# A change to a kernel

A Trainium2 kernel in Tile. Each change is traced through the code before it is run; then its result is given, and at the end why.

## The inputs

From the reference program:

~~~python
kernel_name = 'mk_perceiver_d1_seqx_r2_819b60'
~~~

The reference program's inputs, by name, type and shape:

~~~text
x: float32 [4, 128, 2048]
pos_BxS: int32 [4, 128]
ctx_1024: float32 [4, 2048, 512]
L0_xattn_attn_read_w: float32 [512, 3, 4]
L0_xattn_attn_read_g: float32 [1536]
L0_xattn_attn_read_b: float32 [1536]
L0_xattn_qkv_w: float32 [3, 512, 512]
L0_xattn_attn_wod_w: float32 [520, 512]
L0_xattn_attn_wab_w: float32 [112, 512]
L0_xattn_attn_wab_b: float32 [112]
L0_xattn_attn_du_w: float32 [512, 8]
L0_xattn_attn_du_b: float32 [512]
L0_xattn_mlp_read_w: float32 [512, 2, 4]
L0_xattn_mlp_read_g: float32 [1024]
L0_xattn_mlp_read_b: float32 [1024]
L0_xattn_mlp_wod_w: float32 [520, 2048]
L0_xattn_mlp_wab_w: float32 [112, 2048]
L0_xattn_mlp_wab_b: float32 [112]
L0_xattn_mlp_du_w: float32 [512, 8]
L0_xattn_mlp_du_b: float32 [512]
L0_attn_scales_q: float32 [16, 4096]
L0_attn_scales_k: float32 [16, 1024]
L0_attn_scales_v: float32 [16, 1024]
L0_attn_scales_o: float32 [32, 2048]
L0_attn_qw_q: int32 [2048, 4096]
L0_attn_qw_k: int32 [2048, 1024]
L0_attn_qw_v: int32 [2048, 1024]
L0_attn_qw_o: int32 [4096, 2048]
L0_ffn_base_w: float32 [2048, 2048]
L0_ffn_base_b: float32 [2048]
L0_ffn_A: float32 [64, 2048]
L0_ffn_B: float32 [16, 2048, 64]
L0_ffn_router_w: float32 [16, 2048]
~~~

## The kernel

This version passes the check below. Parts that the changes do not touch are left out, as marked.

~~~python
import collections
import functools
import heapq
import itertools
import math
import operator
from contextlib import ExitStack, contextmanager
import numpy as np
import concourse.bass as bass
import concourse.tile as tile
from concourse import mybir
from concourse.masks import make_causal_mask, make_identity
# ... lines 13 to 19 left out
P = 128
B, S = 4, 128
T = B * S
# ... lines 23 to 36 left out
OUT_LATE = 0.3
EAGER_LAST = 1.0
OUT_AT, OUT_SPAN = 4.3, 1.5
CHAIN, CHAIN_MAX = 0.1, 1.0
ORD2 = "pvsg"
BWQ = 6
SPANS = ((0.35, 0.8), (0.05, 0.75))
BU = 6
BA = 2
NSC = 5
LAST = 0
LN3 = (0, 0.25, 0.5, 0.7)
LD = 0.4
BEFORE = 2
NW3 = 4
NS3 = 8
AHEAD_3 = 5
FIRST_W, FIRST_AT = 1, 2.0
BX, BW, BS2, BSL = 12, 8, 11, 5
ORD1 = ("tensor", "vector", "scalar", "gpsimd")
TV = ()
MIX_P = (1, 3)
SWITCH = 0.2
TILES = 3.0
TAB_A = (True, False)
# ... lines 62 to 67 stand in the diff
    "base13": -477, "base14": 9, "base15": -96, "base16": 1, "base19": -5, "base2": -665, "base20": -64,
    "base22": 17, "base23": -26, "base24": -125, "base25": 45, "base26": 70, "base27": -436, "base28": 53,
    "base30": -225, "base31": -44, "base32": -3, "base34": 73, "base35": -163, "base4": 30, "base5": -455,
    "base6": 382, "base7": 131, "base8": 18, "base9": 30, "bn0": 447, "bn1": -286, "bn2": -65, "bn3": 123,
    "bn3_0": 37, "bn3_1": -40, "bn3_10": -546, "bn3_11": 17, "bn3_12": 5, "bn3_13": 18, "bn3_14": 6,
    "bn3_15": 10, "bn3_16": -26, "bn3_17": 65, "bn3_18": -473, "bn3_2": 80, "bn3_20": -38, "bn3_21": -229,
    "bn3_22": 31, "bn3_24": -14, "bn3_25": -9, "bn3_26": -60, "bn3_27": 33, "bn3_28": -94, "bn3_29": -26,
    "bn3_3": -327, "bn3_30": 3, "bn3_31": -12, "bn3_4": -1, "bn3_5": 49, "bn3_6": -443, "bn3_7": 137,
    "bn3_8": -470, "bn3_9": -194, "bn4": 1846, "bn5": -481, "bn6": -11, "conv0": 30, "conv1": 92, "conv2": 235,
    "conv3": 211, "conv4": -236, "conv5": -1301, "decay0": 55, "decay1": 51, "decay10": -1040, "decay11": -715,
    "decay12": -156, "decay13": 4, "decay14": -185, "decay15": 25, "decay2": -16, "decay3": -625, "decay4": 121,
    "decay5": 16, "decay6": -159, "decay7": -43, "decay8": -688, "decay9": -52, "diag0": -206, "diag1": -5,
    "diag10": -419, "diag11": -209, "diag2": -69, "diag3": -146, "diag5": 40, "diag6": -71, "diag7": -123,
    "diag9": 2, "divide0": 18, "divide1": 16, "divide10": 76, "divide12": 8, "divide13": 177, "divide14": 122,
    "divide15": 11, "divide2": -1, "divide3": -91, "divide5": 125, "divide6": -29, "divide7": 66, "divide8": 19,
    "divide9": 25, "early0": -42, "early1": -62, "early10": 193, "early11": 88, "early12": 194, "early13": 143,
    "early14": -21, "early15": 253, "early16": -145, "early17": 37, "early18": 131, "early19": 124,
    "early2": 34, "early20": 104, "early21": 120, "early22": 34, "early23": 37, "early24": -3, "early25": -13,
    "early26": -452, "early3": -135, "early4": -75, "early5": -154, "early6": -52, "early7": 4, "early8": 42,
    "early9": 95, "enter0": -499, "enter10": -271, "enter11": -260, "enter12": 69, "enter13": 55, "enter14": 71,
    "enter15": -7, "enter16": -120, "enter17": -176, "enter18": -355, "enter19": -4, "enter2": -468,
    "enter20": -184, "enter21": 188, "enter22": 31, "enter23": -180, "enter24": -1267, "enter25": -399,
    "enter26": 25, "enter27": -2, "enter28": -31, "enter29": -103, "enter3": -510, "enter30": -92,
    "enter31": 112, "enter3_0": 78, "enter3_1": 131, "enter3_2": 8, "enter3_3": -543, "enter3_4": 1213,
# ... lines 92 to 176 left out
    "bn3_": 10, "conv": 20, "decay": -5, "decay12": -3, "divide": 110, "enter10": -160, "gated19": -3,
    "gated31": 10, "mix": 75, "mix10": -3, "mix14": -3, "mix15": -80, "mix3": -10, "mix5": -10, "mix6": -20,
    "out_m1": 10, "parts": -160, "parts10": 80, "product10": -3, "product5": -160, "rope2": -40,
    "rows": 160, "scores0": 160, "scores1": 40, "scores2": 40, "select": -5, "select3": 80, "split": -10,
    "spread": -15, "spread20": -40, "spread8": 20, "stat": 120, "stat2": -40, "turn1_": 20, "turn1_10": 40,
    "turn1_3": -10, "turn2_4": 320, "turn3_14": -160, "turn4_0": -10, "turn4_2": 160, "turn4_6": -3,
    "turn5": 20, "values4": -320, "vend": -40, "z2": 320,
}
ZD = (2,)
E, RK = 16, 64
TWO_PI_1 = 6.28125
TWO_PI_2 = float(np.float32(0.0019340515136718750))
TWO_PI_3 = float(np.float32(2 * math.pi - TWO_PI_1 - 0.0019340515136718750))
MAGIC = 12582912.0
PI_IN = float(np.nextafter(np.float32(math.pi), np.float32(0)))
MASKED = -1e30
ROOT_1, ROOT_2 = 32.0 ** -0.25, 128.0 ** -0.25
class Plan:
    TIME = {
        "dma": (0.4, 3.6), "swap": (0.7, 3.6), "block": (0.457, 0.43), "evict_v": (0.662, 0.85),
        "evict_s": (0.575, 0.77), "add": (1.26, 1.38), "reduce": (0.6, 0.72), "exp": (0.575, 0.62), "exps": (2.3, 2.5), "divides": (1.2, 1.36),
        "root": (0.2, 0.26), "divide": (0.3, 0.46), "scores": (1.12, 1.3), "turn": (0.46, 0.6),
        "values": (0.89, 1.1), "half": (0.233, 0.43), "less_v": (0.39, 0.58), "less_s": (0.34, 0.53), "lessadd": (0.70, 0.84), "copy": (0.5, 0.65), "low": (0.61, 0.75),
        "copy_w": (0.85, 1.0), "low_w": (1.0, 1.2),
# ... lines 201 to 214 stand in the diff
            self.last_block = len(self.ops)
        self.ops.append(o)
        return o
    def either(self, sum_, scale, add):
        add.out = sum_.out
        sum_.twins, scale.twins, add.twins = (scale, add), (sum_,), (sum_,)
        scale.add = add
        return sum_
    def run(self):
        free = dict.fromkeys("pvsgS", 0.0)
        room, order, ready = self.room, {id(o): i for i, o in enumerate(self.ops)}, {e: [] for e in free}
        events, now, n = [], 0.0, 0
        for o in self.ops:
            if not o.needs:
                ready[o.engine].append(o)
        while n < len(self.ops):
            moved = False
            for e, todo in ready.items():
                if free[e] > now + 1e-9:
                    continue
                best = None
                for o in todo:
                    if o.add and (free["v"] - now + 0.66 * sum(bool(x.twins) for x in ready["v"]) + 0.19 + TURN
                                  < max(0.77, free["g"] - now + 1.26 * (self.adds - 0.5)) + 1.38):
                        continue
                    if o.at <= now + 1e-9 and (o.takes is None or room[o.takes] > 0):
                        late = min(max(o.chain.end - now - o.time[1], 0.0), CHAIN_MAX) if o.chain else 0.0
                        cost = o.rank + CHAIN * late, order[id(o)]
                        if best is None or cost < least:
                            best, least = o, cost
# ... lines 245 to 250 stand in the diff
                    for o in best.twins:
                        n, o.needs = n + 1, -1
                        if o in ready[o.engine]:
                            ready[o.engine].remove(o)
                if best.add:
                    self.adds += 1
                elif e == "g" and best.twins:
                    self.adds -= 1
                    best.twins[0].end = now + best.time[1]
                if best.takes:
                    room[best.takes] -= 1
                free[e], best.end = now + best.time[0], now + best.time[1]
                heapq.heappush(events, (free[e], n, None))
                heapq.heappush(events, (now + best.time[1], n, best))
            if moved:
                continue
            assert events, "nothing can start"
            now, _, done = heapq.heappop(events)
            if done is None:
# ... lines 270 to 275 stand in the diff
                o.needs -= 1
                o.at = max(o.at, now)
                if o.needs == 0:
                    ready[o.engine].append(o)
class Recorded(Exception):
    pass
class Deferred:
    ENGINES = ("tensor", "vector", "scalar", "gpsimd", "sync")
    class Call:
        __slots__ = (
            "engine", "name", "args", "kwargs", "rank", "index", "needs", "out", "soon", "at", "end", "uses", "cost",
            "lock", "part", "group", "part_of",
        )
    class Engine:
        def __init__(self, owner, name):
            self.owner, self.name = owner, name
        def __getattr__(self, what):
            real = getattr(getattr(self.owner.nc, self.name), what)
            if not self.owner.on or what == "engine":
                return real
            return lambda *a, **k: self.owner.add(self.name, what, a, k)
    def __init__(self, tc, plan):
        self.tc, self.nc, self.on, self.plan = tc, tc.nc, False, plan
        self.calls, self.part, self.history, self.tiles, self.names = [], 0, {}, [], {}
        self.group, self.shift = None, 0
        self.phase, self.table, self.entered, self.masks = [], None, None, {}
        for e in self.ENGINES:
            setattr(self, e, Deferred.Engine(self, e))
    @contextmanager
    def step(self, group, by):
        before, self.group, self.shift = (self.group, self.shift), group, by
        yield
        self.group, self.shift = before
# ... lines 309 to 315 stand in the diff
    def where(self, ap):
        dims = list(ap.ap)
        step = dims[0][0]
        p0, f0 = divmod(ap.offset, step)
        key = (f0, tuple(map(tuple, dims[1:])))
        m = self.masks.get(key)
        if m is None:
            m = 1
            for stride, count in reversed(dims[1:]):
                if stride == 1 and m == 1:
                    m = (1 << count) - 1
                elif stride:
                    m = functools.reduce(operator.or_, (m << stride * j for j in range(count)))
            m <<= f0
            self.masks[key] = m
        return p0, p0 + dims[0][1], m
    def add(self, engine, name, args, kwargs):
        c = Deferred.Call()
        c.engine, c.name, c.args, c.kwargs, c.index, c.part = engine, name, args, kwargs, len(self.calls), self.part
        self.calls.append(c)
        c.group = self.group
        if self.plan:
            return
        c.rank, c.out, c.soon, c.at, c.end, c.uses = c.index * 1.000001 - self.shift, [], [], 0.0, None, []
        aps = [(k, a) for k, a in list(enumerate(args)) + list(kwargs.items()) if isinstance(a, bass.AP)]
        writes = [a for k, a in aps if k in (0, "out", "accum_out")]
        reads = [a for k, a in aps if k not in (0, "out", "accum_out")]
        if name == "matmul" and not kwargs.get("start", True):
            reads.append(writes[0])
        needs = {}
        for write, ap in [(False, a) for a in reads] + [(True, a) for a in writes]:
            if ap.space == bass.MemoryType.DRAM:
                continue
            p0, p1, m = self.where(ap) if ap.space == bass.MemoryType.SB else (0, P, 1)
            past = self.history.setdefault(ap.tensor.name, [])
            for o, w, q0, q1, n in past:
                if (write or w) and o is not c and q0 < p1 and p0 < q1 and m & n:
                    needs[id(o)] = o
            if write:
                past[:] = [h for h in past if not (p0 <= h[2] and h[3] <= p1 and h[4] | m == m)]
            past.append((c, write, p0, p1, m))
            t = self.names.get(ap.tensor.name)
            if t is not None:
                if t not in c.uses:
                    c.uses.append(t)
                    self.tiles[t][2] += 1
        if engine == "scalar":
            kind = self.table_of(name, args)
            if kind and kind != self.table:
                for o in self.phase:
                    needs[id(o)] = o
                self.phase, self.table, self.entered = [], kind, c
            if kind:
                if self.entered is not c:
                    needs[id(self.entered)] = self.entered
                self.phase.append(c)
        c.needs = list(needs.values())
# ... lines 373 to 380 left out
    def price(self, c, reads, writes):
# ... lines 382 to 385 left out
        psum = any(a.space == bass.MemoryType.PSUM for a in reads + writes)
        big = [a for a in reads if size(a) >= 16]
        few = sum(1 for a in reads if size(a) == 1 and wide > 1)
        if c.engine == "tensor":
# ... lines 390 to 392 left out
            elif reads[0].dtype == F32R:
# ... lines 394 to 396 left out
            c.part_of = reads[0].shape[0] < P or writes[0].shape[0] < P
# ... lines 398 to 400 left out
        if c.engine == "sync":
            kb = size(writes[0]) * (writes[0].shape[0] if writes[0].space != bass.MemoryType.DRAM else 128) * 4e-3
            return (0.33 + max(0.0, kb / 300.0 - 0.33), kb / 300.0 + 2.0), False
        if c.engine == "gpsimd":
# ... lines 405 to 411 left out
        if c.engine == "scalar":
# ... lines 413 to 430 left out
    def issue(self, order):
        self.on, self.part = False, self.part + 1
        if not self.plan:
            return
        kinds = {getattr(self.nc, e).engine for e in order}
        calls, self.calls = self.calls, self.calls[:0]
        base = self.plan[2][self.part - 1]
        with self.tc.manual_schedule(engines=kinds) if kinds else ExitStack():
            for i in self.plan[0][self.part - 1]:
                c = calls[i - base]
                getattr(getattr(self.nc, c.engine), c.name)(*c.args, **c.kwargs)
    def solve(self):
# ... lines 443 to 446 left out
        place, queue, room = [0] * len(self.tiles), {}, {}
        tag_of, users, held = [t[0] for t in self.tiles], [t[2] for t in self.tiles], set()
        for tag, bufs, _ in self.tiles:
            room.setdefault(tag, collections.deque(range(bufs)))
        for c in sorted(calls, key=lambda c: c.rank):
            for n in c.uses:
                if n not in held:
                    held.add(n)
                    queue.setdefault(tag_of[n], collections.deque()).append(n)
        held.clear()
        for c in calls:
            for o in c.needs:
                (o.soon if o.engine == c.engine == "tensor" else o.out).append(c)
            c.needs = len(c.needs)
            if not c.needs:
                todo[c.engine].append(c)
        free = dict.fromkeys(self.ENGINES, 0.0)
        now, done, events, port, wants, tick, part = 0.0, 0, [], 0.0, None, itertools.count(1), 0
        same, part_of = None, False
        while done < len(calls):
            moved = False
            for e, ready in todo.items():
                if free[e] > now + 1e-9:
                    continue
                best, last = None, same if e == "tensor" else ()
                for c in ready:
                    rank = c.rank - (1e6 if c.group == last else 0)
                    if c.at > now + 1e-9 or c.part > part or best is not None and rank >= least:
                        continue
                    if all(n in held or room[tag_of[n]] and queue[tag_of[n]][0] == n for n in c.uses):
                        best, least = c, rank
                if best is None:
                    continue
                if best.lock:
                    if port > now + 1e-9:
                        wants = e
                        heapq.heappush(events, (port, -next(tick), None))
                        continue
                    if wants not in (None, e):
                        wants = None
                        heapq.heappush(events, (now + 1e-3, -next(tick), None))
                        continue
                    wants, port = None, now + best.cost[0]
                ready.remove(best)
                order[part].append(best.index)
                done, moved, left[part] = done + 1, True, left[part] - 1
                if not left[part]:
                    part += 1
                for n in best.uses:
                    if n not in held:
                        held.add(n)
                        place[n] = room[tag_of[n]].popleft()
                        queue[tag_of[n]].popleft()
                turn = 0.0
                if e == "tensor":
                    turn = SWITCH if best.part_of != part_of else 0.0
                    same, part_of = best.group, best.part_of
                free[e], best.end = now + best.cost[0] + turn, now + best.cost[1] + turn
                heapq.heappush(events, (free[e], 2 * next(tick), best))
                heapq.heappush(events, (best.end, 2 * next(tick) + 1, best))
# ... lines 507 to 512 left out
            for n in c.uses if k % 2 else ():
                users[n] -= 1
                if not users[n]:
                    room[tag_of[n]].append(place[n])
            for o in c.out if k % 2 else c.soon:
                o.needs -= 1
                o.at = max(o.at, now)
                if not o.needs:
                    todo[o.engine].append(o)
        raise Recorded((order, place, base), now)
class Ring:
    def __init__(self, nc, pool, bufs):
        self.nc, self.pool, self.bufs = nc, pool, bufs
    def tile(self, shape, dtype, tag, name, bufs=None):
        return self.nc.tile(self.pool, shape, dtype, tag, name, bufs or self.bufs)
@with_exitstack
def tile_kernel(ctx: ExitStack, tc: tile.TileContext, io: dict, plan):
    nc = Deferred(tc, plan)
    PSUM = bass.MemoryType.PSUM
    const = ctx.enter_context(tc.tile_pool(name="const", bufs=1))
    big = ctx.enter_context(tc.tile_pool(name="big", bufs=1))
    def over(ap, n):
        return ap.unsqueeze(1).to_broadcast([ap.shape[0], n, ap.shape[1]])
    def heads(ap):
        return ap.rearrange("p (h k) -> p h k", k=P)
    def param(name, shape):
        t = const.tile(shape, F32, tag=name, name=name)
# ... lines 540 to 542 left out
    def ahead(step):
# ... lines 544 to 546 left out
        by = AHEAD_BY.get(f"{step}{n}", AHEAD_BY.get(step, 0))
        return tc.high_priority(by) if by else ExitStack()
    def in_order(names):
        kinds = {"p": nc.tensor, "v": nc.vector, "s": nc.scalar, "g": nc.gpsimd}
        return tc.manual_schedule(engines={kinds[n].engine for n in names}) if names else ExitStack()
    TMPS = {"acc": 3, "kT": 2, "qT": 3, "v": 2, "soft": 2, "softT": 2, "swap": 2, "scaled": NSC}
# ... lines 553 to 572 left out
    R = big.tile([P, KT, T], F32, tag="R", name="R")
# ... lines 574 to 584 left out
    def rstd(pool, var):
        r = pool.tile(list(var.shape), F32, tag="rstd", name="rstd", bufs=6)
        nc.gpsimd.tensor_scalar(r, var, 1e-5, None, ALU.add)
        nc.gpsimd.tensor_tensor(r, r, minus_half[:, : r.shape[1]], ALU.pow)
# ... lines 589 to 593 left out
    class Norm:
# ... lines 595 to 597 left out
        def enter(self, b):
            stats = self.tiny.tile([P, HT, 6], F32, tag="stats", name="stats")
            tok = []
            for t in range(HT):
                with ahead("bn3_"):
# ... lines 603 to 608 left out
                    tok.append(tp)
            with ahead("root3_"):
                mv = self.tiny.tile([P, 2], F32, tag="mv", name="mv")
                nc.vector.bn_aggr(mv, stats.rearrange("p t s -> p (t s)"))
                rs = rstd(self.tiny, mv[:, 1:2])
                nm = self.tiny.tile([P, 1], F32, tag="nmr", name="nmr")
                nc.vector.scalar_tensor_tensor(nm, mv[:, 0:1], -1.0, rs, ALU.mult, ALU.mult)
            with ahead("enter3_"):
                self.z[b] = z = [self.tile() for _ in range(HT)]
                for t in range(HT):
                    if self.grouped:
                        dst = z[t].rearrange("p (i c k) -> p c i k", c=C, k=32)
                        src = tok[t].rearrange("p (c i k) -> p c i k", c=C, k=32)
                    else:
                        dst, src = z[t], tok[t]
                    if t in ZD:
                        nc.vector.tensor_scalar(dst, src, rs, nm, ALU.mult, ALU.add)
                    else:
                        nc.scalar.activation(dst, src, AF.Identity, scale=rs, bias=nm)
        def leave(self, b):
            z = self.z.pop(b)
            bs = slice(b * S, (b + 1) * S)
            for q in range(HT):
                with ahead("turn4_"):
                    tp = self.ps_out()
                    for i in range(4):
                        src = z[q][:, i * P : (i + 1) * P] if self.grouped else z[i][:, q * P : (q + 1) * P]
# ... lines 636 to 642 stand in the diff
        nc.on = True
        hold = Ring(nc, one.enter_context(tc.tile_pool(name="hold", bufs=1)), 1)
        par = one.enter_context(tc.tile_pool(name="par", bufs=1))
        ring = Ring(nc, one.enter_context(tc.tile_pool(name="ring", bufs=1)), 1)
        keep = Ring(nc, one.enter_context(tc.tile_pool(name="keep", bufs=1)), 1)
        tiny = Ring(nc, one.enter_context(tc.tile_pool(name="tiny", bufs=1)), 6)
        early = ExitStack()
        pre = Ring(nc, early.enter_context(tc.tile_pool(name="pre", bufs=1, side="right")), 1)
        temp = [pre, BS2]
        HS = T // 2
        TB = 64
        ALL = slice(None)
        def half(hf):
            return slice(hf * HS, (hf + 1) * HS)
        def slots(pool, tag, bufs, shape, dt=F32):
            return pool.tile(list(shape), dt, tag=tag, name=tag, bufs=bufs)
        def shared(shape, dt=F32):
            return slots(keep, "Y", 8, shape, dt)
        def wt(shape=(P, T), dt=F32):
            return slots(temp[0], "s2", temp[1], shape, dt)
        def short(shape, dt=F32):
            return slots(pre, "X", BX, shape, dt)
        def heavy(shape):
            return slots(ring, "W", BW, shape, F32R)
        def param1(name, shape, pool=par):
            t = pool.tile(shape, F32, tag=name, name=name)
# ... lines 669 to 672 left out
        def at(pair, *index):
# ... lines 674 to 678 left out
        def parts(w, shape, tile_of, on):
            hi, lo = (tile_of([P, 2 * T])[:, : w.shape[1]] for _ in range(2))
# ... lines 681 to 683 left out
            return tuple(a.rearrange("p (a b) -> p a b", b=shape[-1]) for a in (hi, lo))
        def weight(src, shape, tile_of, on):
            return parts(fetch(src, math.prod(shape)), shape, tile_of, on)
# ... lines 687 to 735 left out
        class Read:
# ... lines 737 to 767 left out
            def stat(self):
                mv = tiny.tile([P, 2, 2], F32, tag="mv2", name="mv2")
                tok = []
                with ahead("stat"):
                    for b in range(2):
# ... lines 773 to 782 left out
                        tok.append(tp)
# ... lines 784 to 815 left out
        def diagonals(name, n_out, o):
            out = []
            for t2 in range(2):
# ... lines 819 to 826 left out
                out.append(d)
# ... lines 828 to 849 left out
        def spread_1(r):
# ... lines 851 to 855 left out
            for f in range(2):
# ... lines 857 to 865 left out
                out.append(t)
# ... lines 867 to 887 left out
        class Project:
            def __init__(self, hf, o, read):
                self.hf, self.o, self.read = hf, o, read
            def product(self):
# ... lines 892 to 894 left out
                for j2 in range(2):
                    with ahead("product"):
                        pq = ps_p()
                        for k in range(HT):
                            w = w_qkv[o][k // 2]
                            if o == 2:
                                three(
                                    pq, at(y, ALL, k, slice(j2 * S, (j2 + 1) * S)), at(w, ALL, k % 2),
# ... lines 903 to 907 left out
                        for i in range(2):
                            j = 2 * j2 + i
                            for k in range(HT):
                                w = w_qkv[o][k // 2]
                                three(
                                    pq[:, half(i)], at(w, ALL, k % 2, slice(j * P, (j + 1) * P)),
                                    at(y, ALL, k), k == 0, k == HT - 1,
# ... lines 915 to 917 left out
                    self.raw.append(raw)
# ... lines 919 to 984 left out
        class Write:
# ... lines 986 to 1013 left out
            def select(self):
                rows = [(self.sp, 0), (self.sp, 1), (self.sp, 2), (self.ab, 3)], [(self.rec, c) for c in range(3)]
                self.tables = []
                for n, srcs in enumerate(rows):
                    with ahead("select"):
                        banks = []
                        for i in range(0, len(srcs), 2):
# ... lines 1021 to 1025 left out
                            banks.append(pa.rearrange("p (a s) -> p a s", s=HS)[:, : min(2, len(srcs) - i)])
                        if self.tab:
                            t = self.tab([P, len(srcs), HS])
                            for i, pa in enumerate(banks):
                                nc.scalar.copy(t[:, 2 * i : 2 * i + pa.shape[1]], pa)
                            banks = [t]
                    self.tables.append(banks)
            def decays(self, t):
                delta = self.delta[t // 2][:, t % 2, :]
                r3 = r4[:, 0:3, t, half(self.hf)]
                with ahead("decay"):
# ... lines 1037 to 1043 left out
                    for i, table in enumerate(self.tables[1]):
                        x = e[:, n * i : n * i + table.shape[1]]
# ... lines 1046 to 1079 left out
        if True:
# ... lines 1081 to 1084 left out
            for b in range(B):
                next(norm)
# ... lines 1087 to 1126 left out
        def product_a(hf, out, w):
            for k in range(HT):
                three(out, w(k), at(att[hf].out, ALL, k), k == 0, k == HT - 1)
        def out_a(hf, t2):
            with ahead("out_a"):
                po = ps_p()
                for i in range(2):
                    cols = slice((2 * t2 + i) * P, (2 * t2 + i + 1) * P)
                    product_a(hf, po[:, half(i)], lambda k: at(wod_a[k // 2], ALL, k % 2, cols))
# ... lines 1136 to 1140 left out
        def rows_a(hf):
            pc = ps_p()
            with ahead("rows_a"):
                product_a(hf, pc[:, :HS], lambda k: at(wcat_a, ALL, k))
# ... lines 1145 to 1182 left out
        acc = ps1.tile([P, T], F32, tag="acc", name="acc")
# ... lines 1184 to 1186 left out
        def gate_in(hf, p):
# ... lines 1188 to 1190 left out
            for o in range(2):
                with ahead("gated"):
                    pg.append(ps_p())
                    for i in range(2):
                        for k in range(HT):
                            three(
                                pg[o][:, half(i)], at(w2[o], ALL, k, slice(i * P, (i + 1) * P)),
                                at(ys[hf, o].out, ALL, k), k == 0, k == HT - 1,
# ... lines 1199 to 1208 left out
        def M(hf, p):
# ... lines 1210 to 1213 left out
            return at(N, ALL, slice(2 * p, 2 * p + 2), half(hf))
        m0 = {}
        def low(hf, p):
            with ahead("low"):
                w = weight(io["w_cat_m"][p], (2, P), lambda shape: slots(late, "wcat", 2, [P, 2 * P], F32R), nc.vector)
                for i in range(2):
                    m = 2 * p + i
                    three(acc[:, half(hf)], at(w, ALL, i), at(M(hf, p), ALL, i), m == 0, m == MT - 1)
        def add_x(src, r):
            with ahead("add_x"):
                xf = slots(hold, "st", 3, [P, r.shape[1], HS])
# ... lines 1225 to 1234 left out
        early.close()
        nc.on = True
        norm = ctx.enter_context(tc.tile_pool(name="norm", bufs=1, side="right"))
        N.extend(norm.tile([P, KT, T], F32R, tag=tag, name=tag) for tag in ("Nh", "Nl"))
        late = Ring(nc, one.enter_context(tc.tile_pool(name="late", bufs=1)), 1)
        fa = ctx.enter_context(tc.tile_pool(name="fa", bufs=1, side="right"))
        first_sum = fa.tile([P, EARLY, T], F32, tag="w3", name="first_sum")
        temp[:] = [late, BSL]
        def out_m(hf, t2):
            po = ps_p()
            for i in range(2):
                t = 2 * t2 + i
                for j in range(2):
                    with ahead("load_od"):
                        w = weight(io["w_od_m"][t][:, j * 2 * T : (j + 1) * 2 * T], (8, P), heavy, nc.vector)
                    with ahead("out_m"):
                        for k in range(8):
                            m = 8 * j + k
                            three(po[:, half(i)], at(w, ALL, k), at(M(hf, m // 2), ALL, m % 2), m == 0, m == MT - 1)
# ... lines 1254 to 1262 left out
        def chain(hf):
            w = writes[hf]
            w.rows(acc[:, half(hf)])
# ... lines 1266 to 1283 left out
        chain(0)
# ... lines 1285 to 1317 left out
                    else:
                        part = both if i + j == 0 else wt()
                        for k in range(2):
                            nc.scalar.activation(part[:, half(k)], pm[:, half(k)], AF.Copy, scale=scales[k])
                        if i + j:
                            nc.gpsimd.tensor_tensor(both, both, part, ALU.add)
            if j:
                with ahead("early"):
                    nc.gpsimd.tensor_tensor(both[:, half(0)], both[:, half(0)], both[:, half(1)], ALU.add)
        start = [lambda u=u, j=j: begin(u, j) for u in range(EARLY) for j in range(2)]
        chain(1)
        for t2 in range(2):
            o = out_m(1, t2)
            for i in range(2):
                writes[1].write(2 * t2 + i, o[i])
            start.pop(0)()
        for b in (2, 3):
            norm_2.enter(b)
            start.pop(0)()
        for b in (2, 3):
            norm_2.leave(b)
            start.pop(0)()
        nc.issue(ORD1)
        return cos2, sin2, base_b, s_h, fa, first_sum
    with ExitStack() as one:
# ... lines 1343 to 1352 stand in the diff
        gw, gq, ga = (two.enter_context(tc.tile_pool(name=n, bufs=1)) for n in ("gw", "gq", "ga"))
# ... lines 1354 to 1362 stand in the diff
        ))
        op = plan.op
        ev = {}
        class Stream:
            def __init__(self, src, order, rank, step):
                self.src, self.ready, self.w, self.left = src, {}, {}, {}
                n = (len(order) + 5) // 6
                for c in range(n):
                    a, b = len(order) * c // n, len(order) * (c + 1) // n
                    self.chunk(order[a:b], rank + a * step - LEAD)
            def chunk(self, blocks, rank):
                lo, n = min(blocks), len(blocks)
                box = {}
                def load():
                    box["wi"] = gw.tile([P, 6 * P], I32, tag="wi", name="wi", bufs=4)
                    nc.sync.dma_start(out=box["wi"][:, : n * P], in_=self.src[:, lo * P : (lo + n) * P])
                def convert():
                    w = gq.tile([P, 6 * P], F32R, tag="wq", name="wq", bufs=BWQ)
                    nc.scalar.activation(w[:, : n * P], box["wi"][:, : n * P], AF.Copy, bias=-8.0)
                    for i in range(n):
                        self.w[lo + i] = w[:, i * P : (i + 1) * P]
                got = op("S", "dma", load, rank - DMA_LEAD, takes="wi")
                done = op("s", "conv%d" % n, convert, rank, [got], takes="wq", gives=["wi"])
                left = [n]
                for i in blocks:
                    self.ready[i] = done
                    self.left[i] = left
            def block(self, i, rank, hi_lo, after, how, kind, cols=ALL):
# ... lines 1391 to 1393 left out
                def mul():
                    hi, lo = hi_lo()
                    box["pm"] = pm = ps_u()[:, cols]
                    nc.tensor.matmul(pm, self.w[i], hi, start=True, stop=False)
                    nc.tensor.matmul(pm, self.w[i], lo, start=False, stop=True)
                m = op("p", "block" if cols == ALL else "half", mul, rank, [self.ready[i], *after], takes="u", gives=[] if left[0] else ["wq"], chain=kind[0] if kind else None)
                return how(box, m, rank, kind)
        def take_d(acc, s, part=""):
            def how(box, m, rank, before):
                return op(
                    "v", "less" if part else "evict", lambda: nc.vector.scalar_tensor_tensor(acc(), box["pm"], s, acc(), ALU.mult, ALU.add),
                    rank, [m, *before], gives=["u"],
                )
            return how
        def take_p(acc, s, part=""):
            def how(box, m, rank, before):
                def scale():
                    box["t"] = t = tmp("scaled")[:, : acc().shape[1]]
                    nc.scalar.activation(t, box["pm"], AF.Copy, scale=s)
                sc = op("s", "less" if part else "evict", scale, rank, [m], takes="scaled", gives=["u"])
                return op(
                    "g", part + "add", lambda: nc.gpsimd.tensor_tensor(acc(), acc(), box["t"], ALU.add),
                    rank, [sc, *before], gives=["scaled"],
                )
            return how
        def take(acc, s):
            def how(box, m, rank, before):
                ways = [w(acc, s)(box, m, rank, before) for w in (take_d, take_p)]
                return plan.either(ways[0], plan.ops[-2], ways[1])
            return how
        def take_first(acc, s, part=""):
            def how(box, m, rank, before):
                return op(
                    "s", "less" if part else "evict", lambda: nc.scalar.activation(acc(), box["pm"], AF.Copy, scale=s),
                    rank, [m], takes=None if part else "acc", gives=["u"],
# ... lines 1429 to 1432 left out
        def project(u):
# ... lines 1434 to 1436 left out
            for g in range(KT):
                rank = u + (
# ... lines 1439 to 1442 left out
                def acc(u=u):
                    if u not in accs:
                        accs[u] = first_sum[:, u, :] if begun else tmp("acc")
                    return accs[u][:, cols]
                how = (take_first if g == 0 else take_p if g < NP and u else take_d)(acc, s, part)
                last = st.block(
                    g, rank, lambda g=g: (Nh[:, g, cols], Nl[:, g, cols]), [], how, [last] if last else [], cols
                )
            return last
        def turn_key(u, last, tag, put):
# ... lines 1453 to 1467 left out
            rank = u + 2 - 1
            d = op("S", "swap", swap, rank, [last], takes="swap")
            c = op("g", "add", cos, rank, [last, d], takes=tag, gives=["acc"] if u >= EARLY else [])
            n = op("g", "add", sin, rank, [d, c])
            return op("g", "add", add, rank, [c, n], gives=["swap"])
        def value(u, last, g):
            box = {}
            def turn():
                box["tp"] = tp = ps_a()
                acc = accs.pop(u)
                for b in range(B):
                    nc.tensor.transpose(tp[:, b * P : (b + 1) * P], acc[:, b * S : (b + 1) * S], ident)
# ... lines 1480 to 1482 left out
            t = op("p", "turn", turn, u + 1, [last], takes="a", gives=["acc"] if u >= EARLY else [])
            return op("s", "copy", copy, u + 1, [t], takes="v", gives=["a"])
        def attend(h, rank, key, query, val, final):
            box = {}
            blocks = [slice(b * S, (b + 1) * S) for b in range(B)]
            def scores():
                box["sc"] = sc = ps_a()
# ... lines 1490 to 1510 left out
            def turn():
                box["tp"] = tp = ps_a()
# ... lines 1513 to 1517 left out
            def values():
                box["po"] = po = ps_a()
# ... lines 1520 to 1526 left out
            r = rank - (EAGER if h < NH - 1 else EAGER_LAST)
            sc = op("p", "scores", scores, r, [key, query], takes="a", gives=["qT"] + (["kT"] if final else []))
# ... lines 1529 to 1531 left out
            if whole:
                last = op("s", "exps", lambda: [exp(b) for b in range(B)], r, [mx], takes="soft", gives=["a"])
            for b in range(0 if whole else B):
                last = op("s", "exp", lambda b=b: exp(b), r, [last], takes=None if b else "soft", gives=[] if b < B - 1 else ["a"])
# ... lines 1536 to 1540 left out
            t = op("p", "turn", turn, r, [last], takes="a", gives=["soft"])
            c = op("s", "copy", copy, r, [t], takes="softT", gives=["a"])
            v = op("p", "values", values, r, [c, val], takes="a", gives=["softT"] + (["v"] if final else []))
            h1 = op("s", "copy", high, r, [v], takes="oh")
            return op("v", "low", low, r, [h1], gives=["a"])
        def output(h, rank, ready):
            st = Stream(io["w_o"][h], range(KT), rank, OUT_SPAN / KT)
            for m in range(KT):
                acc = lambda m=m: R[:, m, :]
                s = s_o[:, h * KT + m : h * KT + m + 1]
                how = take(acc, s)
                last = st.block(
                    m, rank + OUT_SPAN * (m + 0.5) / KT, lambda h=h: outs[h], [ready], how,
# ... lines 1554 to 1556 left out
            plan.ops[plan.last_block].gives.append("oh")
        op("S", "dma", lambda: nc.sync.dma_start(out=s_o, in_=io["s_o"]), S_O_AT)
        done = {}
        for g in range(NKV):
# ... lines 1561 to 1563 left out
            for i in range(HEADS):
# ... lines 1565 to 1567 left out
                output(h, u + OUT_AT + 0.5 * i + OUT_LATE * max(0, h - NH + 5), ready)
                done[h] = ready
        M80 = RK + E
        soon = [(io["w_ar"][:, i * 8 * M80 : (i + 1) * 8 * M80], 8 * M80) for i in range(2)]
        soon += [(io["w_base"][0][:, i * 8 * P : (i + 1) * 8 * P], 8 * P) for i in range(FIRST_W)]
        for i, (src, n) in enumerate(soon):
            box = {}
            def load(src=src, n=n, box=box):
                box["w"] = fa.tile([P, 8 * P], F32, tag="w3", name="w3")[:, :n]
                nc.sync.dma_start(out=box["w"], in_=src)
            def high(n=n, box=box, i=i):
                box["hl"] = [fe.tile([P, n], F32R, tag=f"{t}{i}", name=f"{t}{i}") for t in ("fh", "fl")]
                nc.scalar.copy(box["hl"][0], box["w"])
                first_w.append(box["hl"])
            def low(box=box):
                nc.vector.tensor_tensor(box["hl"][1], box["w"], box["hl"][0].bitcast(F32), ALU.subtract)
            r = NU + FIRST_AT + 0.5 * i
            d = op("S", "dma", load, r, [done[NH - 4]], takes="w3")
            h = op("s", "copy_w", high, r, [d])
            op("v", "low_w", low, r, [h], gives=["w3"])
        with in_order(ORD2):
            if nc.plan:
                plan.run()
            else:
                first_w.extend(
# ... lines 1593 to 1604 stand in the diff
            with ahead("split3_"):
                return split_of(src, n)
        def split_of(src, n):
            w = ring.tile([P, 8 * P], F32, tag="w3", name="w3", bufs=2)[:, :n]
            nc.sync.dma_start(out=w, in_=src)
            wh = ring.tile([P, 8 * P], F32R, tag="w3h", name="w3h", bufs=NW3)[:, :n]
            wl = ring.tile([P, 8 * P], F32R, tag="w3l", name="w3l", bufs=NW3)[:, :n]
            split(wh, wl, w)
            return wh, wl
        def three(out, wh, wl, xh, xl, start, stop):
            nc.tensor.matmul(out, wh, xh, start=start, stop=False)
            nc.tensor.matmul(out, wh, xl, start=False, stop=False)
            nc.tensor.matmul(out, wl, xh, start=False, stop=stop)
        lr = ff.tile([P, B, RK + E], F32, tag="lr", name="lr")
        norm = Norm(
            False, ps_q, ps_q, lambda: ring.tile([P, T], F32, tag="scaled", name="scaled", bufs=NS3), Ring(nc, ff, 4)
        )
        M80 = RK + E
        w_ar = first_w[:2]
        lrT = ff.tile([M80, T], F32, tag="lrT", name="lrT")
        def low(cols):
            with ahead("low3_"):
                pr = ps_q()[:M80, : T // 2]
                for k in range(KT):
                    wh, wl = (w[:, k % 8 * M80 : (k % 8 + 1) * M80] for w in w_ar[k // 8])
                    three(pr, wh, wl, Nh[:, k, cols], Nl[:, k, cols], k == 0, k == KT - 1)
                nc.scalar.copy(lrT[:, cols], pr)
        def tok(name, n=E):
            return ff.tile([P, B, n], F32, tag=name, name=name)
# ... lines 1634 to 1652 left out
        def routed():
# ... lines 1654 to 1657 left out
            iot_i = ff.tile([P, B, E], I32, tag="iot_i", name="iot_i")
# ... lines 1659 to 1669 left out
            for n in range(2):
                m, eq, first_, one = tok(f"m{n}", 1), tok(f"eq{n}"), tok(f"first{n}", 1), tok(f"one{n}")
# ... lines 1672 to 1691 left out
        zh = ff.tile([P, E * RK // P, T], F32R, tag="zh", name="zh")
        zl = ff.tile([P, E * RK // P, T], F32R, tag="zl", name="zl")
# ... lines 1694 to 1696 left out
                    zf = ring.tile([P, E * RK], F32, tag="w3", name="z", bufs=2)
# ... lines 1698 to 1735 left out
        while len(ready) < AHEAD_3:
            ready.append(base(len(ready), ps_q()))
        experts_in(comb)
        for m in range(KT):
            finish(m, ready.pop(0))
            while m + len(ready) + 1 < KT and len(ready) < 3:
                ready.append(base(m + len(ready) + 1, ps_q()))
        nc.issue(ORD1)
        if not nc.plan:
            nc.solve()
def _layout(a):
    n = {}
    ca = np.ascontiguousarray
    def feats(w, axis):
        w = np.moveaxis(w, axis, 0)
        w = w.reshape((HT, P, C) + w.shape[1:])
        return np.moveaxis(np.moveaxis(w, 2, 0), (0, 1, 2), (axis, axis + 1, axis + 2))
    def rows(w):
        return w.reshape(-1, P, w.shape[1]).transpose(1, 0, 2)
# ... lines 1755 to 1761 left out
    inv1 = (np.float32(1) / np.float32(10000) ** (np.arange(16, dtype=np.float32) / half)).astype(np.float32)
    inv2 = (np.float32(1) / np.float32(10000) ** (np.arange(0, 128, 2, dtype=np.float32) / np.float32(128))).astype(np.float32)
# ... lines 1764 to 1772 left out
    def low_rank(low, ab):
        z = np.zeros((8,) + ab.shape[1:], ab.dtype)
# ... lines 1775 to 1795 left out
    def by_group(q, k, v, split):
        q, k, v = (split(w).reshape((NKV, -1) + split(w).shape[1:]) for w in (q, k, v))
        return np.concatenate([k, v, q], 1).reshape((NU,) + q.shape[2:])
# ... lines 1799 to 1813 left out
def kernel(**inputs):
# ... lines 1815 to 1817 left out
    def program(plan):
        nc = bacc.Bacc("TRN2", target_bir_lowering=False, num_devices=1, dynamic_dma_scratch_size=SCRATCH)
        io = {
            k: nc.dram_tensor(f"in_{k}", v.shape, mybir.dt.from_np(v.dtype), kind="ExternalInput").ap()
# ... lines 1822 to 1824 left out
        with tile.TileContext(nc) as tc:
            tile_kernel(tc, io, plan)
# ... lines 1827 to 1829 left out
    except Recorded as first:
        nc = program(first.args[0])
# ... lines 1832 to 1834 left out
~~~

## The check

Each version is built for the chip and then run in the instruction-level simulator with its race detector on. The run must end, and the outputs must be finite and agree with the reference within bounds. A version can fail by a data race, a semaphore race, a deadlock, NaN or inf, wrong values, a read of memory that it has not written, or a refusal by the build. The simulator fills memory that was never written with NaN and refuses most reads of bytes that still belong to an earlier tile. Tile gives a tile its slot at its first write; tiles of one tag take their slots in the order in which the code first writes them, while other ready work may be reordered; a deadlock over slots is found when the kernel is built.

## Change 1, to the kernel above

~~~diff
--- before.py
+++ after.py
@@ -62,6 +62,7 @@
 K0 = 2
 EARLY, EARLY_D = 3, ((1, 2), (1, 4), (1, 5), (1, 7), (2, 2), (2, 4), (2, 5), (2, 7))
 SCRATCH = 1024
+BANKS = {"p": 0, "acc": 7, "q": 0, "u": 0, "a": 6}
 RANKS = {
     "add_x0": -255, "add_x1": -392, "add_x2": -371, "add_x3": -320, "add_x4": -281, "add_x5": 320,
     "add_x6": -473, "add_x7": -387, "add_x8": -552, "add_x9": -489, "base0": 108, "base11": -220, "base12": 23,
@@ -201,14 +202,16 @@
         **{"conv%d" % n: (0.1 + 0.107 * n, 0.26 + 0.107 * n) for n in range(1, 7)},
     }
     class Op:
-        __slots__ = ("engine", "time", "emit", "rank", "needs", "takes", "gives", "out", "at", "end", "chain", "twins", "add")
+        __slots__ = ("engine", "time", "emit", "rank", "needs", "takes", "gives", "out", "at", "end", "chain", "twins", "add", "first", "place")
     def __init__(self, room):
         self.room, self.ops, self.last_block, self.adds = dict(room), [], None, 0
+        self.places = {tag: collections.deque(range(room[tag])) for tag in ("u", "a")}
     def op(self, engine, kind, emit, rank, needs=(), takes=None, gives=(), chain=None):
         o = Plan.Op()
         time = self.TIME.get(kind) or self.TIME[kind + "_" + engine]
         o.engine, o.time, o.emit, o.rank, o.takes, o.gives = engine, time, emit, rank, takes, list(gives)
         o.needs, o.out, o.at, o.end, o.chain, o.twins, o.add = len(set(map(id, needs))), [], 0.0, math.inf, chain, (), None
+        o.first = needs[0] if needs else None
         for n in {id(n): n for n in needs}.values():
             n.out.append(o)
         if kind in ("block", "half"):
@@ -245,6 +248,8 @@
                 if best is None:
                     continue
                 todo.remove(best)
+                if best.takes in self.places:
+                    best.place = self.place = self.places[best.takes].popleft()
                 best.emit()
                 moved, n = True, n + 1
                 if best.add or e == "v":
@@ -270,6 +275,11 @@
                 continue
             for tag in done.gives:
                 room[tag] += 1
+                if tag in self.places:
+                    taker = done.first
+                    while taker.takes != tag:
+                        taker = taker.first
+                    self.places[tag].append(taker.place)
             for o in done.out:
                 if o.needs < 0:
                     continue
@@ -309,7 +319,8 @@
     def tile(self, pool, shape, dtype, tag, name, bufs):
         n = len(self.tiles)
         place = self.plan[1][n] if self.plan and n < len(self.plan[1]) else n % bufs
-        t = pool.tile(shape, dtype, tag=f"{tag}{place}", name=name, bufs=1)
+        real = f"bank{BANKS[tag] + place}" if tag in BANKS else f"{tag}{place}"
+        t = pool.tile(shape, dtype, tag=real, name=name, bufs=1)
         self.tiles.append([(id(pool), tag), bufs, 0])
         self.names[t.tensor.name] = n
         return t
@@ -636,7 +647,8 @@
                         nc.tensor.transpose(tp[:, i * P : (i + 1) * P], src, ident)
                     split(N[0][:, 4 * q : 4 * q + 4, bs], N[1][:, 4 * q : 4 * q + 4, bs], heads(tp))
     first = ExitStack()
-    ps1 = Ring(nc, first.enter_context(tc.tile_pool(name="ps1", bufs=1, space=PSUM)), 1)
+    banks = ctx.enter_context(tc.tile_pool(name="banks", bufs=1, space=PSUM))
+    ps1 = Ring(nc, banks, 1)
     def ps_p():
         return ps1.tile([P, T], F32, tag="p", name="ps_p", bufs=7)
     def part_1(one):
@@ -1343,10 +1355,12 @@
         cos2, sin2, base_b, s_h, fa, first_sum = part_1(one)
     tiny = ctx.enter_context(tc.tile_pool(name="tiny", bufs=4))
     Nh, Nl = N
+    def bank(tag):
+        return banks.tile([P, T], F32, tag=f"bank{BANKS[tag] + plan.place}", name=f"ps_{tag}", bufs=1)
     def ps_u():
-        return ps.tile([P, T], F32, tag="u", name="ps_u", bufs=BU)
+        return bank("u")
     def ps_a():
-        return ps.tile([P, T], F32, tag="a", name="ps_a", bufs=BA)
+        return bank("a")
     fe = ctx.enter_context(tc.tile_pool(name="fe", bufs=1, side="right"))
     first_w = []
     with ExitStack() as two:
@@ -1354,9 +1368,6 @@
         s_o = ga.tile([P, NH * KT], F32, tag="s_o", name="s_o")
         def tmp(tag):
             return ga.tile([P, T], F32, tag=tag, name=tag, bufs=TMPS[tag])
-        first.close()
-        second = ExitStack()
-        ps = second.enter_context(tc.tile_pool(name="ps", bufs=1, space=PSUM))
         ALL = slice(0, T)
         plan = Plan(dict(
             w3=1, u=BU, a=BA, wi=4, wq=BWQ, oh=3, **{k: n for k, n in TMPS.items() if k != "scaled"}, scaled=NSC
@@ -1593,12 +1604,11 @@
                     [fe.tile([P, n], F32R, tag=f"{t}{i}", name=f"{t}{i}") for t in ("fh", "fl")]
                     for i, (_, n) in enumerate(soon)
                 )
-        second.close()
     halves = [slice(i * T // 2, (i + 1) * T // 2) for i in range(2)]
-    with tc.tile_pool(name="ff", bufs=1) as ff, tc.tile_pool(name="ps3", bufs=1, space=PSUM) as ps3:
+    with tc.tile_pool(name="ff", bufs=1) as ff:
         nc.on = True
         ring = Ring(nc, ff, 1)
-        ps3 = Ring(nc, ps3, 1)
+        ps3 = Ring(nc, banks, 1)
         def ps_q():
             return ps3.tile([P, T], F32, tag="q", name="ps_q", bufs=8)
         def split_w(src, n):
~~~

### Trace

1. The hunks in order.
   - New table `BANKS`: p→0, acc→7, q→0, u→0, a→6.
   - `Plan.Op` gains `first` and `place`. `Plan` gains `places`, deques for "u" (0..5) and "a" (0..1). `op` stores `needs[0]`.
   - `run`: pops a place before `emit()`. On completion it walks `first` back to the taker and returns its place.
   - `Deferred.tile`: the real tag becomes `bank{BANKS[tag] + place}` for tags in the table.
   - `ps1` wraps one PSUM pool `banks`, entered on `ctx`.
   - `ps_u` and `ps_a` allocate from `banks` with `plan.place`.
   - `first.close()`, `second` and the pool `ps` go.
   - `second.close()` and the pool `ps3` go. `ps3` wraps `banks`.

2. Bank arithmetic. Each tile is [P, T] F32 with T = 512, so 2048 bytes, one bank. p has bufs=7: banks 0..6. acc has bufs=1, so place 0: bank 7. u has BU=6: 0..5. a has BA=2: 6..7. q has bufs=8: 0..7. The distinct real tags are bank0..bank7 with bufs=1, 8 × 2 KiB = 16 KiB. The Trainium skill's PSUM page gives 8 banks of 2 KiB per partition. The total fits exactly, with no second PSUM pool left in the printed lines.

3. Can the recording pass leave that range? There `place = n % bufs`, so p gives 0..6, acc gives 0 and q gives 0..7. Bounds hold. `plan.run()` stands under `if nc.plan:`, so `bank()` is not called in that pass.

4. Which `plan` does `bank` read? `plan` is the parameter of `tile_kernel`, then rebound by `plan = Plan(dict(...`. The closures `ps_u` and `ps_a` are called only from emits, after the rebinding, so `plan.place` is the attribute set by `best.place = self.place = ...popleft()`. `Deferred` keeps the recorded plan in `self.plan`. No name is unbound.

5. Does every caller of `ps_u` or `ps_a` take that tag? `mul` is emitted with `takes="u"`. `turn` in `value`, then `scores`, `turn` and `values` in `attend`, have `takes="a"`. `emit` follows the pop directly, so a stale place of the other tag cannot be read. First trips: the first block gets u place 0, bank 0; the sixth gets bank 5; the first "a" user gets bank 6, the second bank 7.

6. Can `popleft` meet an empty deque? An op is picked only if `room[o.takes] > 0`. `room["u"]` and the deque both start at 6, both drop by one on a take and both rise by one at a give; likewise 2 for "a". They stay equal.

7. Does the walk reach the right taker? Each giver in turn.
   - `take_d`: needs `[m, *before]`, first = m, which takes u.
   - `take_p` scale: needs `[m]`. The add gives only "scaled", which is not in `places`.
   - `take_first`: needs `[m]`.
   - `either`: the sum and the scale both give "u", but choosing one sets the twin's `needs = -1` or removes it. With the vector sum chosen, scale and add are dropped. With the scale chosen, `best.add` drops the sum. One return per take.
   - `value` copy: needs `[t]`, and t takes a.
   - `exps`: needs `[mx]`. Printed lines do not show mx's needs (1529 to 1531); it reduces the scores. The last of four `exp` ops goes exp3→exp2→exp1→exp0. exp0 takes "soft", not "a", so the walk continues to mx and on to `sc`.
   - softmax copy `c`: needs `[t]`, t takes a.
   - `low`: needs `[h1]`; h1 takes "oh", so on to h1.first = v, which takes a. `v` has needs `[c, val]`, but the walk stops at v.
   Other gives (wi, wq, oh, qT, kT, swap, v, soft, softT, acc, w3) fail `tag in self.places`. Each visible walk ends at the op whose tile is freed.

8. Is the giver the last reader of its bank? For scores, mx reads before the exps and the final exp gives. For values, `high` reads on scalar, `low` on vector depends on it and gives. For blocks the single evicting op reads `pm`. A bank's next tile is thus emitted after every accessor of the previous one. Should simulated times be wrong on the chip, the bufs=1 slot still makes the next first write wait for the old tile's accessors. That closes overwrite and bank conflict as questions.

9. Could fixed slots create a cycle? Emission order is one sequence kept by `in_order(ORD2)` for tensor, vector, scalar and gpsimd. Each wait for bank k points to instructions emitted earlier: middle trip, a block reusing bank 3 was popped only after bank 3's evictor had completed in `run`, hence had been emitted. All waits point backwards; no cycle.

10. Boundary of parts 1 and 2. `first.close()` formerly separated them. Now the first u tile in bank 0 is a later tile of the tag that p place 0 used, and its first write waits for that tile. `acc` in bank 7 is last read through `w.rows(acc[:, half(hf)])` in `chain(1)`, issued by `nc.issue(ORD1)` before part 2 emits anything. No printed line of part 2 reads a part-1 PSUM tile. What part 2 does inherit, such as `first_sum` in pool `fa`, is in SBUF.

11. Boundary of parts 2 and 3. q tiles are created after `plan.run()` has emitted every u and a access. Within each bank tag their first writes come after part 2's, since tiles of one tag take their slots in the order of first writes. Waits point backwards again. No printed line of part 3 reads a part-2 PSUM tile.

12. Does sharing one pool disturb `solve`? Its key is `(id(pool), tag)` with the original tag, not `real`. p (7), acc (1) and q (8) remain three rooms. Could q be given a bank that p still holds in the solver's model? Possibly in the model, but between them stands part 2, and the part order `c.part > part` puts every part-3 call after part-1 calls. The real slot wait orders the accesses. Within a part p and acc never share a bank, and q is alone in part 3. Within a tag, places and first-write order come from the same room and queue as before.

13. Accumulate bits. The PSUM page says bits stay with the physical bank and the first matmul must clear them. Part 2 opens with `start=True`; `three` in part 3's `low` gets `k == 0`. Groups in `acc` halves share bank 7, and the call order from `solve` does not depend on the bank name, so the clears fall at the same points of the instruction stream. A moved bank brings no stale partial sum.

14. Do SBUF rings use a tag in `BANKS`? Printed ones use Y, s2, X, W, st, wcat, stats, mv, nmr, rstd, mv2, w3, w3h, w3l, scaled. The "acc" of `tmp` goes through `ga.tile` directly. No clash is visible. Left-out lines cannot be judged.

15. Pool nesting: `banks` is the only PSUM pool and closes with `ctx`; SBUF pools keep their order. Removing `ps` leaves no printed user of it.

16. Weighing. The riskiest new access is the first write of an "a" tile to bank 7 after `acc`, and generally a reused bank named by `plan.place`. It is closed by the bufs=1 slot of `bank7` together with `self.places[tag].append(taker.place)` reaching the right taker. The remaining doubt is unseen needs of mx and unseen tags. The forecast is a pass.

Verdict before the run: it passes the check (chance of passing: 88 in 100).

### Result

The version passed the check. It also gave the right result on a Trainium2 chip.

## Why change 1 passed

A near version deadlocked:

~~~text
DeadlockException: Deadlock detected!
Tile w3_12803 (needed by I-12804, InstDMACopy from kernel.py::1580) is waiting for a slot of tag 'w3' (without tag= or offset=, a tile's tag is its name) of pool 'fa' (bufs=1); all of that tag's slots are held by w3_12704.
Tile wi_5632 (needed by I-5633, InstDMACopy from kernel.py::1381) is waiting for a slot of tag 'wi' (without tag= or offset=, a tile's tag is its name) of pool 'gw' (bufs=4); all of that tag's slots are held by wi_5414, wi_5458, wi_5500, wi_5520.
Tile ps_a_5591 (needed by I-5592, InstMatmult from kernel.py::1524) is waiting for a slot of tag 'bank7' of pool 'banks' (bufs=1); all of that tag's slots are held by ps_a_5528.
[cut]
~~~

From that version to this one:

~~~diff
--- before.py
+++ after.py
@@ -203,7 +203,8 @@
     }
     class Op:
-        __slots__ = ("engine", "time", "emit", "rank", "needs", "takes", "gives", "out", "at", "end", "chain", "twins", "add")
+        __slots__ = ("engine", "time", "emit", "rank", "needs", "takes", "gives", "out", "at", "end", "chain", "twins", "add", "first", "place")
     def __init__(self, room):
         self.room, self.ops, self.last_block, self.adds = dict(room), [], None, 0
+        self.places = {tag: collections.deque(range(room[tag])) for tag in ("u", "a")}
     def op(self, engine, kind, emit, rank, needs=(), takes=None, gives=(), chain=None):
         o = Plan.Op()
@@ -211,4 +212,5 @@
         o.engine, o.time, o.emit, o.rank, o.takes, o.gives = engine, time, emit, rank, takes, list(gives)
         o.needs, o.out, o.at, o.end, o.chain, o.twins, o.add = len(set(map(id, needs))), [], 0.0, math.inf, chain, (), None
+        o.first = needs[0] if needs else None
         for n in {id(n): n for n in needs}.values():
             n.out.append(o)
@@ -247,4 +249,6 @@
                     continue
                 todo.remove(best)
+                if best.takes in self.places:
+                    best.place = self.place = self.places[best.takes].popleft()
                 best.emit()
                 moved, n = True, n + 1
@@ -272,4 +276,9 @@
             for tag in done.gives:
                 room[tag] += 1
+                if tag in self.places:
+                    taker = done.first
+                    while taker.takes != tag:
+                        taker = taker.first
+                    self.places[tag].append(taker.place)
             for o in done.out:
                 if o.needs < 0:
@@ -1347,7 +1356,6 @@
     tiny = ctx.enter_context(tc.tile_pool(name="tiny", bufs=4))
     Nh, Nl = N
-    turns = {"u": itertools.cycle(range(BU)), "a": itertools.cycle(range(BA))}
     def bank(tag):
-        return banks.tile([P, T], F32, tag=f"bank{BANKS[tag] + next(turns[tag])}", name=f"ps_{tag}", bufs=1)
+        return banks.tile([P, T], F32, tag=f"bank{BANKS[tag] + plan.place}", name=f"ps_{tag}", bufs=1)
     def ps_u():
         return bank("u")
~~~

The plan lets a third "a" tile start as soon as either of the two is given back, and tiles need not come back in the order taken. What keeps this right is `self.places[tag].append(taker.place)` together with the `popleft()` before `best.emit()`: the next taker gets a bank whose giver has already completed in the plan, so its slot wait points only to instructions emitted earlier. The walk over `first` must find the op that took the bank. It does so for `low`, by way of `h1` and `v`, and for the block evictors, by way of `m`.

The near version used `next(turns[tag])`. If bank 7's tile comes back while bank 6's is held, `room["a"]` permits a taker, yet the turn may name bank 6; the mirror case names bank 7. The message fits that mirror kind, though it does not print the state of bank 6: `ps_a_5591`, needed by I-5592, waits for `bank7`, held by `ps_a_5528`. The emission order is fixed by `in_order(ORD2)`, so a release that needs an instruction queued behind the waiting one never comes. Which later instruction would free `ps_a_5528` is not named; likely a reader emitted after I-5592. The waits on `wi` and `w3` are likely consequences. The deciding rule comes from the code (a room count is not a bank identity) and the message (`bufs=1` per bank tag).

The trace in hindsight. The forecast was right. Step 9 decided it, resting on steps 6 and 7: equal counts (6 and 2), the right taker found, all slot waits backwards. Step 7 rested on the left-out needs of `mx`, and step 14 on tags in left-out lines. The pass settles for this build that the walk finds a taker and that no deadlock arises. Step 10's claim about bank 7 after `acc`, and step 13's about accumulate bits, are borne out for the values by the right result on the chip. The trace never set the chosen place against a plain rotation, which is where the near version broke.

To carry over. When a planner counts free buffers but the code names physical single-slot banks under a fixed instruction order, check that each new tile gets the bank the planner's release actually freed, and follow the lookup from every releasing op back to its taker.
